# A change to a kernel

A Trainium2 kernel in Tile for eight cores. Each change is traced through the code before it is run; then its result is given, and at the end why.

## The reference

~~~python
import numpy as np
import jax
import jax.numpy as jnp
def _softmax(x, axis=-1):
    return jax.nn.softmax(x, axis=axis)
def _gelu(x):
    return jax.nn.gelu(x, approximate=True)
def _silu(x):
    return jax.nn.silu(x)
def _sigmoid(x):
    return jax.nn.sigmoid(x)
def _layernorm(x, axis=-1, eps=1e-05):
    m = jnp.mean(x, axis=axis, keepdims=True)
    v = jnp.var(x, axis=axis, keepdims=True)
    return (x - m) / jnp.sqrt(v + eps)
def _scatter_add(tgt, idx, src, axis=0):
    return tgt.at[idx].add(src)
def _segment_sum(src, seg, n):
    return jax.ops.segment_sum(src, seg, n)
kernel_name = 'mk_seq_preln_d1_jaxref_r8_98e748'
def setup_float32(seed: int=0):
    np.random.seed(seed)
    _w = jnp.asarray
    def _L0_attn_setup():
        import jax, jax.numpy as jnp
        import numpy as np
        FEATS = 128
        HEAD = 16
        HEAD_DIM = FEATS // HEAD
        EPS = 1e-12
        def _l2norm(t):
            n = jnp.sqrt(jnp.sum(t * t, axis=-1, keepdims=True))
            return t / jnp.maximum(n, EPS)
        key = jax.random.key(0)
        ks = jax.random.split(key, 10)
        s = 0.02
        inp = {'x': jax.random.normal(ks[0], (4, 256, FEATS), dtype=jnp.float32), 'Wq': jax.random.normal(ks[1], (FEATS, FEATS), dtype=jnp.float32) * s, 'bq': jnp.zeros((FEATS,), dtype=jnp.float32), 'Wk': jax.random.normal(ks[2], (FEATS, FEATS), dtype=jnp.float32) * s, 'bk': jnp.zeros((FEATS,), dtype=jnp.float32), 'Wv': jax.random.normal(ks[3], (FEATS, FEATS), dtype=jnp.float32) * s, 'bv': jnp.zeros((FEATS,), dtype=jnp.float32), 'Wo': jax.random.normal(ks[4], (FEATS, FEATS), dtype=jnp.float32) * s, 'bo': jnp.zeros((FEATS,), dtype=jnp.float32), 'm': jnp.full((HEAD,), 0.5, dtype=jnp.float32)}
        return inp
    _L0_attn_in = _L0_attn_setup()
    def _L0_ffn_setup():
        import jax, jax.numpy as jnp
        import numpy as np
        B, S, H, E, K = (4, 256, 128, 8, 2)
        F = 4 * H
        key = jax.random.key(0)
        ks = jax.random.split(key, 6)
        s_h = 1.0 / np.sqrt(H)
        s_f = 1.0 / np.sqrt(F)
        return {'x': jax.random.normal(ks[0], (B, S, H), dtype=jnp.float32), 'Wg': jax.random.uniform(ks[1], (E, H), minval=-s_h, maxval=s_h, dtype=jnp.float32), 'w1': jax.random.uniform(ks[2], (E, H, F), minval=-s_h, maxval=s_h, dtype=jnp.float32), 'b1': jax.random.uniform(ks[3], (E, F), minval=-s_h, maxval=s_h, dtype=jnp.float32), 'w2': jax.random.uniform(ks[4], (E, F, H), minval=-s_f, maxval=s_f, dtype=jnp.float32), 'b2': jax.random.uniform(ks[5], (E, H), minval=-s_f, maxval=s_f, dtype=jnp.float32)}
    _L0_ffn_in = _L0_ffn_setup()
    _d = {'L0_attn_x': _L0_attn_in['x'], 'L0_attn_Wq': _L0_attn_in['Wq'], 'L0_attn_bq': _L0_attn_in['bq'], 'L0_attn_Wk': _L0_attn_in['Wk'], 'L0_attn_bk': _L0_attn_in['bk'], 'L0_attn_Wv': _L0_attn_in['Wv'], 'L0_attn_bv': _L0_attn_in['bv'], 'L0_attn_Wo': _L0_attn_in['Wo'], 'L0_attn_bo': _L0_attn_in['bo'], 'L0_attn_m': _L0_attn_in['m'], 'L0_ffn_Wg': _L0_ffn_in['Wg'], 'L0_ffn_w1': _L0_ffn_in['w1'], 'L0_ffn_b1': _L0_ffn_in['b1'], 'L0_ffn_w2': _L0_ffn_in['w2'], 'L0_ffn_b2': _L0_ffn_in['b2']}
    _x0 = _d['L0_attn_x']
    _d['L0_attn_x'] = jax.random.normal(jax.random.fold_in(jax.random.key(0), 1), (16, 256, 128), dtype=_x0.dtype)
    del _x0
    return _d
def reference_float32(L0_attn_x, L0_attn_Wq, L0_attn_bq, L0_attn_Wk, L0_attn_bk, L0_attn_Wv, L0_attn_bv, L0_attn_Wo, L0_attn_bo, L0_attn_m, L0_ffn_Wg, L0_ffn_w1, L0_ffn_b1, L0_ffn_w2, L0_ffn_b2):
    def _L0_attn_ref(x, Wq, bq, Wk, bk, Wv, bv, Wo, bo, m):
        import jax, jax.numpy as jnp
        import numpy as np
        FEATS = 128
        HEAD = 16
        HEAD_DIM = FEATS // HEAD
        EPS = 1e-12
        def _l2norm(t):
            n = jnp.sqrt(jnp.sum(t * t, axis=-1, keepdims=True))
            return t / jnp.maximum(n, EPS)
        b, n, f = x.shape
        def proj(W, bias):
            y = x @ W + bias
            return y.reshape(b, n, HEAD, HEAD_DIM).transpose(0, 2, 1, 3)
        q = _l2norm(proj(Wq, bq))
        k = _l2norm(proj(Wk, bk))
        v = proj(Wv, bv)
        sim = jnp.einsum('bhid,bhjd->bhij', q, k)
        sigma_m = jax.nn.sigmoid(m).reshape(1, HEAD, 1, 1)
        scaling = jnp.asarray(n, dtype=x.dtype) ** sigma_m
        attn = sim / scaling
        out = jnp.einsum('bhij,bhjd->bhid', attn, v)
        out = out.transpose(0, 2, 1, 3).reshape(b, n, f)
        return out @ Wo + bo
    def _L0_ffn_ref(x, Wg, w1, b1, w2, b2):
        import jax, jax.numpy as jnp
        import numpy as np
        B, S, H, E, K = (4, 256, 128, 8, 2)
        F = 4 * H
        logits = jnp.einsum('bsh,eh->bse', jax.lax.stop_gradient(x), Wg)
        probs = jax.nn.softmax(logits, axis=-1)
        topk_w, topk_idx = jax.lax.top_k(probs, K)
        h = jnp.einsum('bsh,ehf->bsef', x, w1) + b1
        h = jax.nn.gelu(h, approximate=False)
        eo = jnp.einsum('bsef,efh->bseh', h, w2) + b2
        sel = jnp.take_along_axis(eo, topk_idx[..., None], axis=2)
        out = jnp.sum(topk_w[..., None] * sel, axis=2)
        return out
    x = L0_attn_x
    x = x + _L0_attn_ref(_layernorm(x, axis=-1), L0_attn_Wq, L0_attn_bq, L0_attn_Wk, L0_attn_bk, L0_attn_Wv, L0_attn_bv, L0_attn_Wo, L0_attn_bo, L0_attn_m)
    x = x + _L0_ffn_ref(_layernorm(x, axis=-1), L0_ffn_Wg, L0_ffn_w1, L0_ffn_b1, L0_ffn_w2, L0_ffn_b2)
    return x
_drawn_inputs = setup_float32
def setup_float32(seed=0):
    import zlib
    import numpy as np
    out = dict(_drawn_inputs(seed))
    spreads = {'L0_attn_bq': (0.0, 0.597),
     'L0_attn_bk': (0.0, 0.298),
     'L0_attn_bv': (0.0, 0.297),
     'L0_attn_bo': (0.0, 0.1),
     'L0_attn_m': (0.5, 0.6)}
    factors = {'L0_attn_Wk': 3.393, 'L0_attn_Wv': 3.557, 'L0_ffn_b1': 8.0, 'L0_ffn_b2': 6.768}
    for name, (base, spread) in spreads.items():
        noise = np.random.default_rng([zlib.crc32(name.encode()), seed]).standard_normal(out[name].shape)
        drawn = base * np.exp(spread * noise) if base else spread * noise
        out[name] = jnp.asarray(drawn.astype(out[name].dtype))
    for name, factor in factors.items():
        out[name] = (out[name] * factor).astype(out[name].dtype)
    return out
def setup_inputs():
    return {k: jnp.asarray(v).astype(jnp.bfloat16) for k, v in setup_float32(0).items()}
def reference(**inputs):
    out = reference_float32(**{k: v.astype(jnp.float32) for k, v in inputs.items()})
    return jax.tree.map(lambda v: v.astype(jnp.bfloat16), out)
~~~

## The kernel

This version passes the check below.

~~~python
import concourse.bass as bass
import concourse.tile as tile
from concourse import mybir
from concourse.libnrt import PhysicalAddress, get_dma_mask_from_physical, logical_to_physical_core_id
F32 = mybir.dt.float32
BF = mybir.dt.bfloat16
ALU = mybir.AluOpType
ACTF = mybir.ActivationFunctionType
AX = mybir.AxisListType
ENG = mybir.EngineType
def input_shard_spec():
    return {"L0_attn_x": (("core_a", "core_b", "hbm"), None, None)}
def kernel(tc: tile.TileContext, ins: dict, outs: list) -> None:
    nc = tc.nc
    ins = {k: v[:] for k, v in ins.items()}
    out = outs[0][:]
    x = ins["L0_attn_x"]
    E, C = 8, 4
    ctx = []
    def pool(name, **kw):
        p = tc.tile_pool(name=name, **kw)
        ctx.append(p)
        return p.__enter__()
    cst = pool("cst", bufs=1)
    wk = pool("wk", bufs=2)
    gp = pool("gp", bufs=3)
    ps = pool("ps", bufs=2, space=bass.MemoryType.PSUM)
    ev_a = cst.tile([128, 7, 256], BF, name="ev_a")
    ev_b = cst.tile([64, 2, 7, 256], BF, name="ev_b")
    ov_a = out.rearrange("(r b) (p j) f -> b p r (j f)", r=8, j=2)[0]
    ov_b = out.rearrange("(r b) (j p t) f -> b j p r (t f)", r=8, j=2, t=2)[1]
    xt = cst.tile([128, 2, 2, 128], BF, name="xt")
    wkqv = cst.tile([128, 3, 128], BF, name="wkqv")
    bkqv = cst.tile([128, 3, 128], BF, name="bkqv")
    wo2 = cst.tile([128, 2, 128], BF, name="wo2")
    bo_bc = cst.tile([128, 128], BF, name="bo_bc")
    bo_col = cst.tile([128, 1], BF, name="bo_col")
    mcol = cst.tile([128, 1], BF, name="mcol")
    wg = cst.tile([8, 128], BF, name="wg")
    b2r = cst.tile([128, 128], BF, name="b2r")
    w1 = cst.tile([128, 8, 512], BF, name="w1")
    w1c = cst.tile([128, 8, 512], BF, name="w1c")
    w1p = cst.tile([128, 8, 512], BF, name="w1p")
    w2 = cst.tile([128, 8, 4, 128], BF, name="w2")
    nc.vector.memset(b2r[:], 0.0)
    w1v = ins["L0_ffn_w1"].rearrange("e h f -> h e f")
    w2v = ins["L0_ffn_w2"].rearrange("e (p c) h -> p e c h", c=4)
    xv = [x.rearrange("b (p j) f -> b p j f", j=2)[0], x.rearrange("b (j p t) f -> b t p j f", j=2, t=2)[1]]
    def bcast(name):
        return ins["L0_attn_" + name].unsqueeze(0).to_broadcast([128, 128])
    nc.sync.dma_start(out=xt[:, 0], in_=xv[0])
    nc.scalar.dma_start(out=wkqv[:, 0, :], in_=ins["L0_attn_Wk"])
    nc.sync.dma_start(out=wkqv[:, 1, :], in_=ins["L0_attn_Wq"])
    nc.sync.dma_start(out=bkqv[:, 0, :], in_=bcast("bk"))
    nc.sync.dma_start(out=bkqv[:, 1, :], in_=bcast("bq"))
    nc.sync.dma_start(out=xt[64:128, 1], in_=xv[1][1])
    nc.sync.dma_start(out=bkqv[:, 2, :], in_=bcast("bv"))
    nc.sync.dma_start(out=bo_col[:], in_=ins["L0_attn_bo"].unsqueeze(1))
    def load_w1(a, b):
        nc.sync.dma_start(out=w1[:, a:b, :], in_=w1v[:, a:b, :])
        nc.sync.dma_start(out=w1c[:, a:b, :], in_=w1v[127:128, a:b, :].to_broadcast([128, b - a, 512]))
    load_w1(0, 1)
    nc.sync.dma_start(out=wg[:], in_=ins["L0_ffn_Wg"])
    nc.sync.dma_start(out=bo_bc[:], in_=bcast("bo"))
    load_w1(1, 2)
    nc.sync.dma_start(out=w1p[127:128, :, :], in_=ins["L0_ffn_b1"].unsqueeze(0))
    nc.sync.dma_start(out=w2[:, 0:2], in_=w2v[:, 0:2])
    load_w1(2, 4)
    load_w1(4, 6)
    nc.sync.dma_start(out=b2r[0:8, :], in_=ins["L0_ffn_b2"])
    nc.sync.dma_start(out=w2[:, 2:4], in_=w2v[:, 2:4])
    load_w1(6, 8)
    nc.sync.dma_start(out=w2[:, 4:6], in_=w2v[:, 4:6])
    nc.sync.dma_start(out=w2[:, 6:8], in_=w2v[:, 6:8])
    guard = tc.manual_schedule(engines={ENG.PE, ENG.Activation, ENG.DVE, ENG.Pool})
    guard.__enter__()
    nc.scalar.preload_act_table_set("natural_log_exp_and_others")
    ones = cst.tile([128, 256], BF, name="ones")
    nc.vector.memset(ones[:, 0:128], 1.0)
    nc.vector.memset(ones[:, 128:256], 1.0)
    nc.gpsimd.dma_start(out=wkqv[:, 2, :], in_=ins["L0_attn_Wv"])
    ident = cst.tile([128, 128], BF, name="ident")
    nc.gpsimd.affine_select(out=ident[:], in_=ones[:, 0:128], pattern=[[1, 128]], compare_op=ALU.is_equal,
                            fill=0.0, base=0, channel_multiplier=-1)
    nc.gpsimd.dma_start(out=xt[0:64, 1], in_=xv[1][0])
    nc.gpsimd.dma_start(out=mcol[:], in_=ins["L0_attn_m"].unsqueeze(1).to_broadcast([16, 8]))
    nc.gpsimd.dma_start(out=wo2[:, 1, :], in_=ins["L0_attn_Wo"])
    blk = cst.tile([128, 16, 8], BF, name="blk")
    nc.gpsimd.affine_select(out=blk[:], in_=ones[:, 0:128].rearrange("p (h d) -> p h d", d=8), pattern=[[-8, 16], [0, 8]],
                            compare_op=ALU.is_ge, fill=0.0, base=0, channel_multiplier=1)
    nc.gpsimd.affine_select(out=blk[:], in_=blk[:], pattern=[[8, 16], [0, 8]],
                            compare_op=ALU.is_ge, fill=0.0, base=7, channel_multiplier=-1)
    cen = cst.tile([128, 128], BF, name="cen")
    mean_m = cst.tile([128, 128], BF, name="mean_m")
    eps = cst.tile([128, 1], F32, name="eps")
    mhalf = cst.tile([128, 2], F32, name="mhalf")
    mone = cst.tile([128, 1], F32, name="mone")
    junk = cst.tile([128, 1], F32, name="junk")
    xT2 = [cst.tile([128, 256], BF, name=f"xT2{b}") for b in range(2)]
    smask = cst.tile([128, 128], F32, name="smask")
    wgt = cst.tile([128, 16], BF, name="wgt")
    th = cst.tile([128, 1], F32, name="th")
    sh = cst.tile([128, 1], F32, name="sh")
    wc = cst.tile([128, 3, 128], BF, name="wc")
    xbo = cst.tile([128, 2, 2, 128], F32, name="xbo")
    xbo_add = lambda b: nc.gpsimd.tensor_tensor(
        xbo[:, b], xt[:, b], bo_bc[:].unsqueeze(1).to_broadcast([128, 2, 128]), ALU.add)
    gbf = [cst.tile([128, 2, 128], BF, name=f"gbf{b}") for b in range(2)]
    def misc(shape, dt, name):
        return ps.tile(shape, dt, name=name, tag="misc", bufs=2)
    def eo(shape, dt, name):
        return ps.tile(shape, dt, name=name, tag="eo", bufs=2)
    def prep(e, eng=None):
        (eng or nc.gpsimd).tensor_tensor(w1p[0:127, e, :], w1[0:127, e, :], w1c[0:127, e, :], ALU.subtract)
    def prep_h(e, u):
        v = [t[0:127, e, :].rearrange("h (p c) -> h p c", c=4)[:, :, 2 * u : 2 * u + 2] for t in (w1p, w1, w1c)]
        nc.gpsimd.tensor_tensor(v[0], v[1], v[2], ALU.subtract)
    nc.vector.memset(mean_m[:], 1.0 / 128)
    nc.vector.memset(eps[:], 1e-5)
    nc.vector.memset(mhalf[:], -0.5)
    nc.vector.memset(mone[:], -1.0)
    for b in range(2):
        nc.vector.memset(xT2[b][96:128, :], 1.0)
        nc.vector.memset(gbf[b][:], 0.0)
    nc.vector.tensor_scalar(cen[:], ident[:], -1.0 / 128, None, ALU.add)
    p_warm = eo([128, 256], F32, "p_warm")
    def fill(n, w=256):
        for _ in range(n):
            nc.tensor.matmul(p_warm[:, 0:w], ones[:, 0:128], ones[:, 0:w], start=True, stop=True)
    def head_scale_a():
        nc.scalar.activation(th[:], mcol[:], ACTF.Exp, scale=-1.0)
    def head_scale_b1():
        nc.gpsimd.tensor_scalar(th[:], th[:], 1.0, 1e30, ALU.add, ALU.min)
    def head_scale_b2():
        nc.gpsimd.tensor_tensor(th[:], th[:], mone[:], ALU.pow)
    def head_scale_c():
        nc.scalar.activation(sh[:], th[:], ACTF.Exp, scale=-5.545177444479562)
    def head_scale_d():
        nc.gpsimd.tensor_scalar(smask[:], blk[:].rearrange("p h d -> p (h d)"), sh[:], None, ALU.mult)
    mean_wo = cst.tile([128, 1], F32, name="mean_wo")
    def wo_center():
        nc.vector.tensor_reduce(mean_wo[:], wo2[:, 1, :], AX.X, ALU.add)
        nc.gpsimd.tensor_scalar(mean_wo[:], mean_wo[:], 1.0 / 128, None, ALU.mult)
        nc.gpsimd.tensor_scalar(wo2[:, 0, :], wo2[:, 1, :], mean_wo[:], None, ALU.subtract)
    nid8 = cst.tile([8, 8], BF, name="nid8")
    nc.vector.tensor_scalar(nid8[:], ident[:8, :8], -1.0, None, ALU.mult)
    def gate_w_a():
        S[0]["p_wg"] = misc([128, 8], F32, "p_wg")
        nc.tensor.matmul(S[0]["p_wg"][:], wg[:], ident[:8, :8], start=True, stop=False)
        nc.tensor.matmul(S[0]["p_wg"][:], wg[:, 127:128].to_broadcast([8, 128]), nid8[:], start=False, stop=True)
    def gate_w_b():
        nc.vector.tensor_copy(wgt[:, 0:8], S[0]["p_wg"][:])
        nc.vector.tensor_tensor(wgt[:, 8:16], S[0]["p_wg"][:], wgt[:, 0:8], ALU.subtract)
    S = [dict(), dict()]
    def stats(b, j):
        if j == 0:
            S[b]["st"] = wk.tile([128, 2, 6], F32, name="st1")
        nc.vector.bn_stats(out=S[b]["st"][:, j, :], in_=xt[:, b, j, :])
    def aggr(b):
        S[b]["mv"] = wk.tile([128, 2, 2], F32, name="mv1")
        for j in range(2):
            nc.vector.bn_aggr(out=S[b]["mv"][:, j, :], in_=S[b]["st"][:, j, :])
    def tp1(b):
        S[b]["xT"] = wk.tile([128, 256], BF, name="xT")
        S[b]["p_t"] = misc([128, 256], BF, "p_t")
        for j in range(2):
            nc.tensor.transpose(S[b]["p_t"][:, j * 128 : (j + 1) * 128], xt[:, b, j, :], ident[:])
    def tp1_copy(b):
        nc.scalar.copy(S[b]["xT"][:], S[b]["p_t"][:])
    def stds(b):
        s = S[b]
        s["lnv"] = wk.tile([128, 2], F32, name="lnv")
        s["std"] = wk.tile([128, 2], F32, name="std")
        nc.scalar.activation(s["lnv"][:], s["mv"][:, :, 1], ACTF.Ln, bias=eps[:])
        nc.scalar.activation(s["std"][:], s["lnv"][:], ACTF.Exp, scale=0.5)
    def rstds(b):
        s = S[b]
        s["rstd"] = wk.tile([128, 2], F32, name="rstd")
        nc.scalar.activation(s["rstd"][:], s["lnv"][:], ACTF.Exp, scale=-0.5)
    def wc_mm(i):
        S[0]["p_wc"] = (misc if i == 1 else eo)([128, 128], F32, "p_wc")
        nc.tensor.matmul(S[0]["p_wc"][:], cen[:], wkqv[:, i, :], start=True, stop=True)
        nc.vector.tensor_copy(wc[:, i, :], S[0]["p_wc"][:])
    def wc_mm2_pe():
        S[0]["p_wc"] = eo([128, 128], F32, "p_wc")
        nc.tensor.matmul(S[0]["p_wc"][:], cen[:], wkqv[:, 2, :], start=True, stop=True)
    def wc_mm2_dve():
        nc.vector.tensor_copy(wc[:, 2, :], S[0]["p_wc"][:])
    def main_k(b):
        s = S[b]
        s["pk"] = [ps.tile([128, 512], F32, name=f"pk{j}", tag="h", bufs=4) for j in range(2)]
        main_i(b, 0)
    def main_i(b, i):
        for j in range(2):
            nc.tensor.matmul(S[b]["pk"][j][:, i * 128 : (i + 1) * 128], S[b]["xT"][:, j * 128 : (j + 1) * 128],
                             wc[:, i, :], start=(i == 0), stop=False)
    def bias_kq(b, j):
        s = S[b]
        nc.tensor.matmul(s["pk"][j][:, 0:256], s["dg"][:, j, :], bkqv[:, 0:2, :], start=False, stop=True)
    def v_mm(b):
        s = S[b]
        if b == 0:
            pv = misc([128, 2, 128], F32, "pv")
            s["pv"] = [pv[:, j, :] for j in range(2)]
        else:
            s["pv"] = [s["pk"][j][:, 256:384] for j in range(2)]
        for j in range(2):
            nc.tensor.matmul(s["pv"][j], s["xT"][:, j * 128 : (j + 1) * 128], wc[:, 2, :], start=True, stop=False)
            nc.tensor.matmul(s["pv"][j], s["dg"][:, j, :], bkqv[:, 2, :], start=False, stop=True)
    def diag(b, j):
        s = S[b]
        if j == 0:
            s["dg"] = wk.tile([128, 2, 128], BF, name="dg")
        nc.vector.tensor_scalar(s["dg"][:, j, :], ident[:], s["std"][:, j : j + 1], None, ALU.mult)
    def clamp(b):
        s = S[b]
        s["cl"] = wk.tile([128, 2], F32, name="cl")
        nc.vector.tensor_scalar(s["cl"][:], s["rstd"][:], 1e12, None, ALU.mult)
    def norm_sq(b, j):
        s = S[b]
        if j == 0:
            s["sq"] = wk.tile([128, 2, 256], F32, name="sq")
            s["ss"] = wk.tile([128, 2, 32], F32, name="ss")
        nc.scalar.activation(s["sq"][:, j, :], s["pk"][j][:, 0:256], ACTF.Square)
    def norm_red(b, j):
        s = S[b]
        nc.vector.tensor_reduce(s["ss"][:, j, :], s["sq"][:, j, :].rearrange("p (h d) -> p h d", d=8), AX.X, ALU.add)
    def norm_rs_a(b, j=slice(0, 2)):
        ss = S[b]["ss"]
        nc.scalar.activation(ss[:, j], ss[:, j], ACTF.Ln)
    def norm_rs_b(b, j=slice(0, 2)):
        ss = S[b]["ss"]
        nc.scalar.activation(ss[:, j], ss[:, j], ACTF.Exp, scale=-0.5)
    def std_b():
        s = S[1]
        s["std"] = wk.tile([128, 2], F32, name="std")
        nc.scalar.activation(s["std"][:], s["lnv"][:], ACTF.Exp, scale=0.5)
    def norm_mul(b, j):
        s = S[b]
        if j == 0:
            s["kq"] = wk.tile([128, 2, 256], BF, name="kq")
            s["kh"], s["qh"] = s["kq"][:, :, 0:128], s["kq"][:, :, 128:256]
        nc.vector.scalar_tensor_tensor(
            s["kq"][:, j, :].rearrange("p (h d) -> p h d", d=8),
            s["ss"][:, j, :].unsqueeze(2).to_broadcast([128, 32, 8]), s["cl"][:, j : j + 1],
            s["pk"][j][:, 0:256].rearrange("p (h d) -> p h d", d=8), ALU.min, ALU.mult)
    def vcopy(b, j, eng="act"):
        s = S[b]
        if "vv" not in s:
            s["vv"] = wk.tile([128, 2, 128], BF, name="vv")
        if eng == "act":
            nc.scalar.activation(s["vv"][:, j, :], s["pv"][j], ACTF.Copy, scale=s["rstd"][:, j : j + 1])
        else:
            nc.vector.tensor_scalar(s["vv"][:, j, :], s["pv"][j], s["rstd"][:, j : j + 1], None, ALU.mult)
    def q_tp(b):
        s = S[b]
        s["qT"] = wk.tile([128, 256], BF, name="qT")
        s["p_qt"] = misc([128, 256], BF, "p_qt")
        for j in range(2):
            nc.tensor.transpose(s["p_qt"][:, j * 128 : (j + 1) * 128], s["qh"][:, j, :], ident[:])
    def q_copy(b):
        if b:
            nc.vector.tensor_copy(S[b]["qT"][:], S[b]["p_qt"][:])
        else:
            nc.scalar.copy(S[b]["qT"][:], S[b]["p_qt"][:])
    def vk(b):
        s = S[b]
        s["p_vm"] = (eo if b == 0 else misc)([128, 3, 128], F32, "p_vm")
        for j in range(2):
            nc.tensor.matmul(s["p_vm"][:, 0, :], s["vv"][:, j, :], s["kh"][:, j, :], start=(j == 0), stop=(j == 1))
    def vk_mask(b):
        s = S[b]
        s["vkm"] = wk.tile([128, 128], BF, name="vkm")
        nc.vector.tensor_tensor(s["vkm"][:], s["p_vm"][:, 0, :], smask[:], ALU.mult)
    def m_a():
        s = S[0]
        mb = wk.tile([128, 2, 128], BF, name="mb")
        nc.tensor.matmul(s["p_vm"][:, 1, :], s["vkm"][:], wo2[:, 0, :], start=True, stop=True)
        nc.vector.tensor_copy(mb[:, 0, :], s["p_vm"][:, 1, :])
        s["mb"] = mb
    def m_a2():
        s = S[0]
        nc.tensor.matmul(s["p_vm"][:, 2, :], s["vkm"][:], wo2[:, 1, :], start=True, stop=True)
    def m_a3():
        nc.vector.tensor_copy(S[0]["mb"][:, 1, :], S[0]["p_vm"][:, 2, :])
    def yc_pre():
        s = S[0]
        s["p_yc"] = misc([128, 2, 128], F32, "p_yc")
        nc.tensor.matmul(s["p_yc"][:], bo_col[:].to_broadcast([128, 128]), cen[:].unsqueeze(1).to_broadcast([128, 2, 128]),
                         start=True, stop=False)
        for j in range(2):
            nc.tensor.matmul(s["p_yc"][:, j, :], s["xT"][:, j * 128 : (j + 1) * 128], cen[:], start=False, stop=False)
    def yc():
        s = S[0]
        for j in range(2):
            nc.tensor.matmul(s["p_yc"][:, j, :], s["qT"][:, j * 128 : (j + 1) * 128], s["mb"][:, 0, :],
                             start=False, stop=(j == 1))
    def ln2_sq():
        s = S[0]
        s["sqy"] = wk.tile([128, 2, 128], F32, name="sqy")
        s["ssy"] = wk.tile([128, 2], F32, name="ssy")
        for j in range(2):
            nc.scalar.activation(s["sqy"][:, j, :], s["p_yc"][:, j, :], ACTF.Square, accum_out=s["ssy"][:, j : j + 1])
    def ln2_rs():
        s = S[0]
        nc.scalar.activation(s["ssy"][:], s["ssy"][:], ACTF.Ln, scale=1.0 / 128, bias=eps[:])
        norm_rs_a(1)
        nc.scalar.activation(s["ssy"][:], s["ssy"][:], ACTF.Exp, scale=-0.5)
        norm_rs_b(1)
    def ln2_xh(j):
        s = S[0]
        if j == 0:
            s["xh"] = wk.tile([128, 2, 128], BF, name="xh2")
        nc.vector.tensor_scalar(s["xh"][:, j, :], s["p_yc"][:, j, :], s["ssy"][:, j : j + 1], None, ALU.mult)
    def ln2_tp(j):
        s = S[0]
        if j == 0:
            s["p_t2"] = [misc([128, 128], BF, f"p_t2{i}") for i in range(2)]
        nc.tensor.transpose(s["p_t2"][j][:], s["xh"][:, j, :], ident[:])
    def ln2_a2(j):
        nc.vector.tensor_copy(xT2[0][0:127, j * 128 : (j + 1) * 128], S[0]["p_t2"][j][0:127, :])
    def m_b():
        s = S[1]
        s["mb"] = wk.tile([128, 2, 128], BF, name="mb")
        nc.tensor.matmul(s["p_vm"][:, 2, :], s["vkm"][:], wo2[:, 1, :], start=True, stop=True)
    def m_b2():
        nc.vector.tensor_copy(S[1]["mb"][:, 1, :], S[1]["p_vm"][:, 2, :])
    def y_mm(b, p, stop):
        s = S[b]
        for j in range(2):
            nc.tensor.matmul(p[:, j, :], s["qT"][:, j * 128 : (j + 1) * 128], s["mb"][:, 1, :], start=True, stop=stop)
    def ln2_b0():
        S[1]["p_y"] = misc([128, 2, 128], F32, "p_y")
        y_mm(1, S[1]["p_y"], True)
    def ln2_b1a():
        s = S[1]
        s["st2"] = wk.tile([128, 2, 6], F32, name="st2")
        s["x1s"] = wk.tile([128, 2, 128], F32, name="x1s")
        nc.vector.tensor_tensor(s["x1s"][:], s["p_y"][:], xbo[:, 1], ALU.add)
    def ln2_b1b(j):
        nc.vector.bn_stats(out=S[1]["st2"][:, j, :], in_=S[1]["x1s"][:, j, :])
    def ln2_b1c():
        s = S[1]
        s["mv"] = mv = wk.tile([128, 2, 2], F32, name="mv2")
        s["rs"] = rs = wk.tile([128, 2], F32, name="rs2")
        for j in range(2):
            nc.vector.bn_aggr(out=mv[:, j, :], in_=s["st2"][:, j, :])
        nc.vector.tensor_scalar(rs[:], mv[:, :, 1], 1e-5, None, ALU.add)
        nc.gpsimd.tensor_tensor(rs[:], rs[:], mhalf[:], ALU.pow)
    def ln2_b2():
        s = S[1]
        x1s, mv, rs = s["x1s"], s["mv"], s["rs"]
        xh = wk.tile([128, 2, 128], BF, name="xh2")
        for j in range(2):
            nc.vector.tensor_scalar(xh[:, j, :], x1s[:, j, :], mv[:, j, 0:1], rs[:, j : j + 1], ALU.subtract, ALU.mult)
        s["xh"] = xh
    def ln2_b3():
        S[1]["p_t2"] = misc([128, 256], BF, "p_t2")
        for j in range(2):
            nc.tensor.transpose(S[1]["p_t2"][:, j * 128 : (j + 1) * 128], S[1]["xh"][:, j, :], ident[:])
    def ln2_b4():
        nc.scalar.copy(xT2[1][0:127, :], S[1]["p_t2"][0:127, :])
    def gate_a1(b):
        p_g = misc([128, 2, 8], F32, "p_g")
        for j in range(2):
            for i in range(2):
                nc.tensor.matmul(p_g[:, j, :], xT2[b][:, j * 128 : (j + 1) * 128], wgt[:, i * 8 : (i + 1) * 8],
                                 start=(i == 0), stop=(i == 1))
        return p_g
    def gate_a2(b, p_g):
        s = S[b]
        for n in ("msk", "d", "t", "mx"):
            s[n] = wk.tile([128, 2, 8], F32, name=n)
        for j in range(2):
            nc.vector.max(out=s["mx"][:, j, :], in_=p_g[:, j, :])
    def gate_a3(b, p_g):
        s = S[b]
        mx, msk, d, t = s["mx"], s["msk"], s["d"], s["t"]
        nc.vector.tensor_tensor(d[:], p_g[:], mx[:, :, 0:1].to_broadcast([128, 2, 8]), ALU.subtract)
        nc.vector.tensor_tensor(msk[:], p_g[:], mx[:, :, 1:2].to_broadcast([128, 2, 8]), ALU.is_ge)
    def gate_a4(b):
        nc.scalar.activation(S[b]["t"][:], S[b]["d"][:], ACTF.Tanh, scale=0.5)
    def gate_b1(b):
        s = S[b]
        s["sm"] = wk.tile([128, 2], F32, name="sm")
        s["gate"] = wk.tile([128, 2, 8], F32, name="gate")
        s["gT"] = wk.tile([128, 256], BF, name="gT")
        s["ex"] = wk.tile([128, 2, 8], F32, name="ex")
        nc.vector.tensor_scalar(s["d"][:], s["t"][:], -1.0, 1.0, ALU.mult, ALU.add)
    def gate_b1r(b):
        s = S[b]
        nc.vector.reciprocal(s["d"][:], s["d"][:])
    def gate_b2(b):
        s = S[b]
        nc.vector.scalar_tensor_tensor(s["ex"][:], s["t"][:], 1.0, s["d"][:], ALU.add, ALU.mult)
    def gate_b2r(b):
        s = S[b]
        nc.vector.tensor_reduce(s["sm"][:], s["ex"][:], AX.X, ALU.add)
        nc.vector.tensor_tensor(s["d"][:], s["ex"][:], s["msk"][:], ALU.mult)
    def gate_b3r(b):
        nc.vector.reciprocal(S[b]["sm"][:], S[b]["sm"][:])
    def gate_b3(b):
        s = S[b]
        nc.vector.tensor_tensor(s["gate"][:], s["d"][:], s["sm"][:].unsqueeze(2).to_broadcast([128, 2, 8]), ALU.mult)
    def gate_b4(b):
        s = S[b]
        nc.vector.tensor_copy(gbf[b][:, :, 0:8], s["gate"][:])
    def x1_a():
        s = S[0]
        s["p_y"] = p_y = eo([128, 2, 128], F32, "p_y")
        nc.tensor.matmul(p_y[:], ident[:], xt[:, 0], start=True, stop=False)
        nc.tensor.matmul(p_y[:], mean_m[:], bo_bc[:].unsqueeze(1).to_broadcast([128, 2, 128]), start=False, stop=False)
        for j in range(2):
            nc.tensor.matmul(p_y[:, j, :], s["qT"][:, j * 128 : (j + 1) * 128], s["mb"][:, 1, :],
                             start=False, stop=(j == 1))
    def x1_a2():
        s = S[0]
        s["x1s"] = wk.tile([128, 2, 128], F32, name="x1s")
        nc.vector.tensor_copy(s["x1s"][:], s["p_y"][:])
    def gate_c(b):
        s = S[b]
        s["p_gt"] = misc([128, 256], BF, "p_gt")
        for j in range(2):
            nc.tensor.transpose(s["p_gt"][:, j * 128 : (j + 1) * 128], gbf[b][:, j, :], ident[:])
    def gate_c2(b):
        nc.vector.tensor_copy(S[b]["gT"][:], S[b]["p_gt"][:])
    def gate_d(b):
        s = S[b]
        s["p_b2"] = misc([128, 2, 128], F32, "p_b2")
        for j in range(2):
            nc.tensor.matmul(s["p_b2"][:, j, :], s["gT"][:, j * 128 : (j + 1) * 128], b2r[:], start=True, stop=True)
    def gate_d2(b):
        s = S[b]
        nc.vector.tensor_tensor(s["x1s"][:], s["p_b2"][:], s["x1s"][:], ALU.add)
    w1x = w1p[:].rearrange("h e (p c) -> h e c p", c=4)
    def up(e):
        hs = []
        for u in range(2):
            p_h = eo([128, 2, 256], F32, "p_h") if e == 1 else ps.tile([128, 2, 256], F32, name="p_h", tag="h", bufs=4)
            for c in range(2):
                nc.tensor.matmul(p_h[:, c, :], w1x[:, e, 2 * u + c, :], xT2[0][:], start=True, stop=True)
            hs.append(p_h)
        return gp.tile([128, 4, 256], BF, name="g"), hs
    def up_j(e, j, hs):
        for u in range(2):
            for c in range(2):
                nc.tensor.matmul(hs[u][:, c, j * 128 : (j + 1) * 128], w1x[:, e, 2 * u + c, :],
                                 xT2[0][:, j * 128 : (j + 1) * 128], start=True, stop=True)
    def act(gh, mid=None):
        g, hs = gh
        for u in range(2):
            nc.scalar.activation(g[:, 2 * u : 2 * u + 2, :], hs[u][:], ACTF.Gelu)
            if u == 0 and mid is not None:
                mid()
    def down_a(e, gh):
        s = S[0]
        g = gh[0]
        p_e = eo([128, 2, 128], F32, "p_e")
        s.setdefault("p_e", []).append(p_e)
        for j in range(2):
            for c in range(C):
                nc.tensor.matmul(p_e[:, j, :], g[:, c, j * 128 : (j + 1) * 128], w2[:, e, c, :],
                                 start=(c == 0), stop=(c == C - 1))
    def acc_a(e, j):
        s = S[0]
        dst = s["mine"] if e == E - 1 else s["x1s"]
        nc.vector.scalar_tensor_tensor(dst[:, j, :], s["p_e"][e][:, j, :], s["gate"][:, j, e : e + 1], s["x1s"][:, j, :],
                                       ALU.mult, ALU.add)
    def up_b(j, e):
        g = gp.tile([128, 4, 128], BF, name="gb", bufs=4)
        p_h = ps.tile([128, 4, 128], F32, name="p_h", tag="h", bufs=4)
        for c in range(C):
            nc.tensor.matmul(p_h[:, c, :], w1x[:, e, c, :], xT2[1][:, j * 128 : (j + 1) * 128], start=True, stop=True)
        nc.scalar.activation(g[:], p_h[:], ACTF.Gelu)
        return g
    def down_b(j, e, g):
        s = S[1]
        p_e = (eo if e % 2 else misc)([128, 128], F32, "p_e")
        for c in range(C):
            nc.tensor.matmul(p_e[:], g[:, c, :], w2[:, e, c, :], start=(c == 0), stop=(c == C - 1))
        gate = s["gate"][:, j, e : e + 1]
        x1, mine = s["x1s"][:, j, :], s["mine"][:, j, :]
        if j == 0 or e < 4:
            nc.vector.scalar_tensor_tensor(mine if e == E - 1 else x1, p_e[:], gate, x1, ALU.mult, ALU.add)
        elif e == 5:
            s["odd"] = wk.tile([128, 128], F32, name="odd")
            nc.vector.tensor_scalar(s["odd"][:], p_e[:], gate, None, ALU.mult)
        else:
            acc = s["odd"][:] if e == 7 else x1
            nc.vector.scalar_tensor_tensor(acc, p_e[:], gate, acc, ALU.mult, ALU.add)
            if e == E - 1:
                nc.vector.tensor_tensor(mine, x1, s["odd"][:], ALU.add)
    def send(k, cc, sem):
        if k == 0:
            src, own = S[0]["mine"][:].rearrange("p j f -> p (j f)"), ov_a[:, 0, :]
            land, rows = ev_a[:], ov_a[:, 1:8, :]
        else:
            src = S[1]["mine"][:, k - 1, :]
            own = out.rearrange("(r b) (j p t) f -> r b j t p f", r=8, j=2, t=2)[0, 1, k - 1]
            land, rows = ev_b[:, k - 1], ov_b[k - 1, :, 1:8, :]
        for arm in tc.SwitchCoreId([ENG.Pool, ENG.SP], n=256):
            rank = arm.logical % 8
            base = arm.logical - rank
            if rank == 0:
                total = 0
                for r in range(1, 8):
                    core = logical_to_physical_core_id(base + r, arm.node_id_4, trn_type="TRN2")
                    total += bin(get_dma_mask_from_physical(core, arm.pa.phys)).count("1")
                if k:
                    total *= 2
                    for t in range(2):
                        nc.gpsimd.dma_start(out=own[t], in_=src[t * 64 : (t + 1) * 64, :])
                else:
                    nc.gpsimd.dma_start(out=own, in_=src)
                cc.wait_entry_barrier(synchronizes=[land])
                cc.wait_inc(sem, total, acquire=[land])
                nc.sync.dma_start(out=rows, in_=land)
            else:
                core = logical_to_physical_core_id(base, arm.node_id_4, trn_type="TRN2")
                pa = PhysicalAddress.from_phys(core)
                mask = get_dma_mask_from_physical(arm.pa.phys, core)
                dst = land[:, rank - 1, :]
                if k:
                    pairs = [(dst[:, t * 128 : (t + 1) * 128], src[t * 64 : (t + 1) * 64, :]) for t in range(2)]
                else:
                    pairs = [(dst, src)]
                for d, sr in pairs:
                    cc.remote_dma(d, sr, remote_sem=sem, pid=pa.pnc, routing_id=pa.rid, dma_engine_mask=mask)
    for b in range(2):
        S[b]["mine"] = cst.tile([128, 2, 128], BF, name=f"mine{b}")
    with tc.collective(replica_groups=[list(range(8))], shared_outs=[ev_a[:], ev_b[:]], sems=3) as cc:
        fill(8)
        stats(0, 0)
        stats(0, 1)
        aggr(0)
        tp1(0)
        tp1_copy(0)
        stds(0)
        rstds(0)
        head_scale_a()
        fill(1)
        wc_mm(0)
        fill(1)
        wc_mm(1)
        main_k(0)
        wc_mm2_pe()
        diag(0, 0)
        main_i(0, 1)
        diag(0, 1)
        wc_mm2_dve()
        bias_kq(0, 0)
        norm_sq(0, 0)
        bias_kq(0, 1)
        norm_sq(0, 1)
        tp1(1)
        tp1_copy(1)
        clamp(0)
        stats(1, 0)
        stats(1, 1)
        head_scale_b1()
        head_scale_b2()
        v_mm(0)
        main_k(1)
        main_i(1, 1)
        norm_red(0, 0)
        norm_rs_a(0, 0)
        norm_red(0, 1)
        head_scale_c()
        norm_rs_b(0, 0)
        norm_rs_a(0, 1)
        head_scale_d()
        wo_center()
        aggr(1)
        vcopy(0, 0)
        norm_rs_b(0, 1)
        nc.scalar.activation(S[1].setdefault("lnv", wk.tile([128, 2], F32, name="lnv"))[:], S[1]["mv"][:, :, 1],
                             ACTF.Ln, bias=eps[:])
        vcopy(0, 1)
        std_b()
        fill(5)
        rstds(1)
        norm_mul(0, 0)
        norm_mul(0, 1)
        yc_pre()
        vk(0)
        q_tp(0)
        nc.vector.tensor_copy(junk[:], smask[:, 0:1])
        diag(1, 0)
        vk_mask(0)
        diag(1, 1)
        q_copy(0)
        bias_kq(1, 0)
        norm_sq(1, 0)
        m_a()
        bias_kq(1, 1)
        norm_sq(1, 1)
        yc()
        m_a2()
        v_mm(1)
        norm_red(1, 0)
        norm_red(1, 1)
        ln2_sq()
        ln2_rs()
        m_a3()
        prep(0)
        prep(1)
        xbo_add(1)
        for e in range(2, E - 2):
            prep(e)
        nc.scalar.preload_act_table_set("gelu_and_others")
        gate_w_a()
        fill(2)
        x1_a()
        fill(1)
        clamp(1)
        gate_w_b()
        ln2_xh(0)
        ln2_xh(1)
        hs = [ps.tile([128, 2, 256], F32, name="p_h", tag="h", bufs=4) for u in range(2)]
        gs = [(gp.tile([128, 4, 256], BF, name="g"), hs)]
        for j in range(2):
            ln2_tp(j)
            ln2_a2(j)
        for j in range(2):
            up_j(0, j, hs)
        vcopy(1, 1)
        norm_mul(1, 0)
        vcopy(1, 0)
        p_g = gate_a1(0)
        x1_a2()
        norm_mul(1, 1)
        act(gs[0])
        gs.append(up(1))
        gs.append(up(2))
        vk(1)
        q_tp(1)
        gate_a2(0, p_g)
        gate_a3(0, p_g)
        gate_a4(0)
        act(gs[1])
        vk_mask(1)
        gate_b1(0)
        gate_b1r(0)
        q_copy(1)
        gate_b2(0)
        gate_b2r(0)
        gate_b3r(0)
        half = [(j, e) for j in range(2) for e in range(E)]
        hs = []
        for i in range(E):
            if 1 < i < E - 2:
                gs.append(up(i + 2))
            if i == 0:
                gs.append(up(3))
                m_b()
                m_b2()
                gate_b3(0)
                gate_b4(0)
            if i == 2:
                gate_c(0)
            if i == 4:
                gate_d(0)
            if i == 5:
                p_g = gate_a1(1)
                gate_a2(1, p_g)
            if i == 6:
                hs += [up_b(*half[0]), up_b(*half[1])]
            if i == 7:
                hs += [up_b(*half[2]), up_b(*half[3])]
            down_a(i, gs[i])
            if i + 2 < E:
                act(gs[i + 2])
            if i == 4:
                ln2_b3()
                ln2_b4()
            if i == 0:
                acc_a(0, 0)
                acc_a(0, 1)
                prep(E - 2)
                prep_h(E - 1, 0)
            if i == 1:
                ln2_b0()
                ln2_b1a()
            if i == 2:
                ln2_b1b(0)
                ln2_b1b(1)
                ln2_b1c()
                prep_h(E - 1, 1)
                gate_c2(0)
            if i == 3:
                ln2_b2()
            if i in (1, 2, 3, 4):
                acc_a(i, 0)
                acc_a(i, 1)
            if i == 4:
                gate_d2(0)
            if i == 5:
                acc_a(5, 0)
                gate_a3(1, p_g)
                gate_a4(1)
                acc_a(5, 1)
            if i == 6:
                gate_b1(1)
                gate_b1r(1)
                acc_a(6, 0)
                gate_b2(1)
                acc_a(6, 1)
                gate_b2r(1)
                gate_b3r(1)
                gate_b3(1)
                gate_b4(1)
            if i == 7:
                acc_a(7, 0)
                acc_a(7, 1)
        send(0, cc, cc.sems[0])
        for i, (j, e) in enumerate(half):
            if i == 4:
                gate_c(1)
                gate_c2(1)
            if i == 6:
                gate_d(1)
            down_b(j, e, hs[i])
            if i + 4 < len(half):
                hs.append(up_b(*half[i + 4]))
            if i == 6:
                gate_d2(1)
            if e == E - 1:
                send(1 + j, cc, cc.sems[1 + j])
    guard.__exit__(None, None, None)
    for p in reversed(ctx):
        p.__exit__(None, None, None)
~~~

## The check

Each version is built for the chip and then run in the instruction-level simulator with its race detector on. The run must end, and the outputs must be finite and agree with the reference within bounds. A version can fail by a data race, a semaphore race, a deadlock, NaN or inf, wrong values, a read of memory that it has not written, or a refusal by the build. The simulator fills memory that was never written with NaN and refuses most reads of bytes that still belong to an earlier tile. Tile gives a tile its slot at its first write; tiles of one tag take their slots in the order in which the code first writes them, while other ready work may be reordered; a deadlock over slots is found when the kernel is built.

## Change 1, to the kernel above

~~~diff
--- before.py
+++ after.py
@@ -26,7 +26,8 @@
     gp = pool("gp", bufs=3)
     ps = pool("ps", bufs=2, space=bass.MemoryType.PSUM)
     ev_a = cst.tile([128, 7, 256], BF, name="ev_a")
-    ev_b = cst.tile([64, 2, 7, 256], BF, name="ev_b")
+    ev_b = cst.tile([64, 7, 256], BF, name="ev_b")
+    ev_c = cst.tile([128, 7, 128], BF, name="ev_c")
     ov_a = out.rearrange("(r b) (p j) f -> b p r (j f)", r=8, j=2)[0]
     ov_b = out.rearrange("(r b) (j p t) f -> b j p r (t f)", r=8, j=2, t=2)[1]
     xt = cst.tile([128, 2, 2, 128], BF, name="xt")
@@ -497,7 +498,11 @@
         else:
             src = S[1]["mine"][:, k - 1, :]
             own = out.rearrange("(r b) (j p t) f -> r b j t p f", r=8, j=2, t=2)[0, 1, k - 1]
-            land, rows = ev_b[:, k - 1], ov_b[k - 1, :, 1:8, :]
+            land, rows = ev_b[:], ov_b[0, :, 1:8, :]
+            if k == 2:
+                land = ev_c[:]
+                rows = out.rearrange("(r b) (j p) f -> b j p r f", r=8, j=2)[1, 1, :, 1:8, :]
+                own = out.rearrange("(r b) (j p) f -> r b j p f", r=8, j=2)[0, 1, 1]
         for arm in tc.SwitchCoreId([ENG.Pool, ENG.SP], n=256):
             rank = arm.logical % 8
             base = arm.logical - rank
@@ -506,7 +511,7 @@
                 for r in range(1, 8):
                     core = logical_to_physical_core_id(base + r, arm.node_id_4, trn_type="TRN2")
                     total += bin(get_dma_mask_from_physical(core, arm.pa.phys)).count("1")
-                if k:
+                if k == 1:
                     total *= 2
                     for t in range(2):
                         nc.gpsimd.dma_start(out=own[t], in_=src[t * 64 : (t + 1) * 64, :])
@@ -520,7 +525,7 @@
                 pa = PhysicalAddress.from_phys(core)
                 mask = get_dma_mask_from_physical(arm.pa.phys, core)
                 dst = land[:, rank - 1, :]
-                if k:
+                if k == 1:
                     pairs = [(dst[:, t * 128 : (t + 1) * 128], src[t * 64 : (t + 1) * 64, :]) for t in range(2)]
                 else:
                     pairs = [(dst, src)]
@@ -528,7 +533,7 @@
                     cc.remote_dma(d, sr, remote_sem=sem, pid=pa.pnc, routing_id=pa.rid, dma_engine_mask=mask)
     for b in range(2):
         S[b]["mine"] = cst.tile([128, 2, 128], BF, name=f"mine{b}")
-    with tc.collective(replica_groups=[list(range(8))], shared_outs=[ev_a[:], ev_b[:]], sems=3) as cc:
+    with tc.collective(replica_groups=[list(range(8))], shared_outs=[ev_a[:], ev_b[:], ev_c[:]], sems=3) as cc:
         fill(8)
         stats(0, 0)
         stats(0, 1)
~~~

### Trace

1. Hunks in order.
 - Hunk 1: `ev_b` goes from [64, 2, 7, 256] to [64, 7, 256] BF. A new `ev_c` [128, 7, 128] BF appears in pool `cst` (bufs=1) under its own tag.
 - Hunk 2: in `send`, the landing for k=1 is `ev_b[:]` with `rows` = `ov_b[0, :, 1:8, :]`. For k=2, `land`, `rows` and `own` are replaced by `ev_c[:]` and two new views of `out`.
 - Hunk 3: the receiver's doubling of `total` and its two-part own store now happen only for k=1.
 - Hunk 4: the sender's split into two remote DMAs now happens only for k=1.
 - Hunk 5: `shared_outs` gains `ev_c[:]`, with `sems=3` unchanged.

2. Space in hunk 1. Old `ev_b` took 2·7·256·2 = 7168 bytes per partition. New `ev_b` takes 3584 and `ev_c` 7·128·2 = 1792, so 5376 in all. The total shrinks, so space cannot be the cause of a refusal.

3. k=1 after the edit. `land` = `ev_b[:]` is [64, 7, 256]. `dst = land[:, rank - 1, :]` is [64, 256], split into `dst[:, 0:128]` from `src[0:64, :]` and `dst[:, 128:256]` from `src[64:128, :]`. `rows` is `ov_b` at b=1, j=0: p=64, r=1..7, (t f)=256, so [64, 7, 256], matching `land`. Partition p with t lands at token 2p+t of batch 2r+1. Whether that is the right token depends on how partitions of `mine` map to tokens, which step 6 needs as well.

4. k=2 semaphore count. Does the receiver wait for what the senders post? Each rank 1..7 now issues one `cc.remote_dma` with `pairs = [(dst, src)]`, and the receiver sums the popcount of each sender's mask once, with no doubling because `if k == 1` is false. That is the accounting k=0 uses: one DMA per rank, one mask popcount per rank. For k=1 there are two DMAs per rank and the total is doubled. The three sends use `cc.sems[0]`, `[1]` and `[2]`, one each, so increments of one send cannot meet another's wait. Neither a hang nor a shared semaphore comes from this hunk.

5. k=2 shapes and ordering.
 - Sender: `dst = land[:, rank - 1, :]` is [128, 128]; rank 1 takes index 0, rank 4 takes 3, rank 7 takes 6. `src` = `S[1]["mine"][:, 1, :]` is [128, 128] BF. Equal.
 - Receiver: `rows` from `"(r b) (j p) f -> b j p r f"` with r=8, j=2 gives b=2, j=2, p=128, r=8, f=128. Index `[1, 1, :, 1:8, :]` gives [128, 7, 128], equal to `land`.
 - `own` from `"(r b) (j p) f -> r b j p f"` at `[0, 1, 1]` is [128, 128], equal to `src`, stored by the unsplit `dma_start`.
 - `cc.wait_entry_barrier(synchronizes=[land])` and `cc.wait_inc(sem, total, acquire=[land])` name `ev_c[:]`, the very tile the Sync-queue store reads, and `ev_c[:]` is in `shared_outs`. The seven ranks fill all seven slots, so no byte of `ev_c` is read unwritten.
 - In DRAM, k=1 writes tokens 0..127 of the odd batches and k=2 writes tokens 128..255, while k=0 writes the even batches. These are disjoint, so no two stores collide.
 - DMAs touch only SBUF and DRAM, and the destination dim 0 is the partition in each SBUF view. The operands are legal.

6. Which token does partition q of `mine[:, 1, :]` hold? The input load decides it: `xv` element 1 is `x.rearrange("b (j p t) f -> b t p j f", j=2, t=2)[1]`, so p runs to 64, and within a batch token = 128j + 2p + t. The loads are `xt[64:128, 1]` from `xv[1][1]` (t=1) and `xt[0:64, 1]` from `xv[1][0]` (t=0). So partition q = 64t + p at index j holds token 128j + 2p + t.
 Does anything reorder tokens between there and `mine`? `tp1(1)` transposes `xt[:, 1, j, :]`, giving columns in partition order. `main_i` and `v_mm` take those columns j·128..(j+1)·128 as the stationary operand, returning rows in the same order. `q_tp` gives `qT` with the same columns, `y_mm` uses `qT` as stationary and returns rows q, and `xbo[:, 1]` is added on the same partitions. `ln2_b3`, `up_b(j, e)` and `down_b(j, e, g)` likewise keep q as the column, then the row. `mine[:, j, :]` thus holds token 128j + 2p + t at q = 64t + p.

7. Back to k=1 with that map: `ev_b` partition p, columns t·128.., goes to (t f) of `ov_b`, token 2p+t. The own store uses `own[t]`, indexed t, p, f. Both undo the interleave, and j=0 is right.

8. k=2 with that map. The new `rows` and `own` split tokens as `(j p)` with p=128, so partition q goes to token 128 + q. Trips by hand:
 - q=0 (t=0, p=0): holds token 128, stored at 128. Right.
 - q=1 (t=0, p=1): holds token 130, stored at 129. Wrong.
 - q=63 (p=63): holds token 254, stored at 191.
 - q=64 (t=1, p=0): holds token 129, stored at 192.
 - q=127 (t=1, p=63): holds token 255, stored at 255. Right.
 A fixed row needs 2p+t = 64t+p, which gives p=0 with t=0 or p=63 with t=1, so two rows of 128. Could the remote DMA undo the permutation? It copies `src` to `land[:, rank - 1, :]` partition for partition, with no t split, so the sender does not. The same holds for rank 0's own store and for all seven peers.

9. Size of the error. In each of the eight odd batches, 126 of 256 rows carry another token's output. Those rows are x plus attention plus expert terms of a different, independently drawn normal x, so they differ by order 1, far beyond any rounding allowance. All values stay finite.

10. Weighing. Counts, shapes, semaphores and space close, and no step found an unordered access. The one fault found is the partition-to-token map in the new `rows` and `own`, which occurs on every schedule and shows only when outputs are compared. The forecast is finite but wrong values in the second half of every odd batch.

Verdict before the run: it gives wrong values (chance of passing: 3 in 100).

### Result

The version gave wrong values.

~~~text
AssertionError: relative error 6.956112e-01 > 2e-2
assert 0.6956112342183441 < 0.02
~~~

## Trying a fix

Step 8 found this fault. Exchanging 126 of 256 rows in odd batches affects 0.246 of all rows; unrelated rows give about sqrt(2·0.246) = 0.70, likely the printed 6.956112e-01. Loading batch 1's second half plainly supplies the order that `rows` and `own` assume, keeping single transfers.

~~~diff
--- before.py
+++ after.py
@@ -55,5 +55,6 @@
     nc.sync.dma_start(out=bkqv[:, 0, :], in_=bcast("bk"))
     nc.sync.dma_start(out=bkqv[:, 1, :], in_=bcast("bq"))
-    nc.sync.dma_start(out=xt[64:128, 1], in_=xv[1][1])
+    nc.sync.dma_start(out=xt[64:128, 1, 0, :], in_=xv[1][1][:, 0, :])
+    nc.sync.dma_start(out=xt[:, 1, 1, :], in_=x[1, 128:256, :])
     nc.sync.dma_start(out=bkqv[:, 2, :], in_=bcast("bv"))
     nc.sync.dma_start(out=bo_col[:], in_=ins["L0_attn_bo"].unsqueeze(1))
@@ -84,5 +85,5 @@
     nc.gpsimd.affine_select(out=ident[:], in_=ones[:, 0:128], pattern=[[1, 128]], compare_op=ALU.is_equal,
                             fill=0.0, base=0, channel_multiplier=-1)
-    nc.gpsimd.dma_start(out=xt[0:64, 1], in_=xv[1][0])
+    nc.gpsimd.dma_start(out=xt[0:64, 1, 0, :], in_=xv[1][0][:, 0, :])
     nc.gpsimd.dma_start(out=mcol[:], in_=ins["L0_attn_m"].unsqueeze(1).to_broadcast([16, 8]))
     nc.gpsimd.dma_start(out=wo2[:, 1, :], in_=ins["L0_attn_Wo"])
~~~

The three loads cover `xt[:, 1]` exactly once. Index 1 then holds token 128 + q, matching `ev_c`; index 0 keeps the interleave that k=1 undoes. `vk` sums over all tokens, and the other work is per row, so a consistent row order is harmless. The remote counts and SBUF space stay unchanged. One more input DMA and its slices are a small build risk; Tile orders their readers. A pass is strongly expected. Chance of passing: 94 in 100.

The patched version passed the check.

The run confirms that the patched version builds, ends without a reported race and agrees with the reference; it was not run on a chip. The patch cures the fault: load and store now use one row order for index 1 of batch 1. It keeps `ev_c` and the unsplit k=2 transfers, and gives up only the t-interleaved input order there, at the price of one more input DMA. T-split stores of both `ev_c` and rank 0's own rows would be another place to mend.

## Why change 1 failed

The rule is that a store has to undo the row order that the load set up. The transposes and matmuls between them bring each token's row back to the partition that it was loaded on, so the rearrange of the `xt[:, 1]` loads fixes the order in `mine`. Before the change, the t-split `own`, the two pairs and the (t f) columns of `ov_b` undid it for both halves. By the code's own addressing, a chip would store the same misplaced rows (not run).

The trace in hindsight. The forecast was right. Step 6 decided it by deriving the token that each partition holds, and step 8 carried that to the stores. The recount gives 126 wrong rows per odd batch, 1008 of 4096 in all, as step 9's count implies. The result bears out step 9's estimate of a large finite error. It reports no hang or race, consistent with steps 4 and 5. The patched version left the new stores alone and changed only the order in which index 1 is loaded, and it passed, which agrees with step 6.

To carry over. When the split or the view of a load or a store changes, derive which token each partition holds from the input load's rearrange and the steps after it, and test a few partitions against the new store's rearrange; matching shapes prove nothing about row order.
